# A change to a kernel

A Trainium2 kernel in raw Bass. Each change is traced through the code before it is run; then its result is given, and at the end why.

## The inputs

From the reference program:

~~~python
kernel_name = 'mk_audio_tower_d2_tok_audfeat256_r4_0c0dd4'
~~~

The reference program's inputs, by name, type and shape:

~~~text
x: float32 [64, 375, 16]
L0_tok_W: float32 [64, 256]
L0_tok_b: float32 [64]
L0_tok_gamma: float32 [64]
L0_tok_beta: float32 [64]
L0_attn_Wq: float32 [64, 64]
L0_attn_Wk: float32 [32, 64]
L0_attn_Wv: float32 [32, 64]
L0_attn_Wo: float32 [64, 64]
L0_ffn_gate_w: float32 [64, 8]
L0_ffn_gate_b: float32 [8]
L0_ffn_W1: float32 [8, 64, 128]
L0_ffn_b1: float32 [8, 128]
L0_ffn_W2: float32 [8, 128, 64]
L0_ffn_b2: float32 [8, 64]
L1_attn_x_mix: float32 [6, 64]
L1_attn_W_r: float32 [64, 64]
L1_attn_W_k: float32 [64, 64]
L1_attn_W_v: float32 [64, 64]
L1_attn_W_o: float32 [64, 64]
L1_attn_A_w: float32 [64, 64]
L1_attn_B_w: float32 [64, 64]
L1_attn_b_w: float32 [64]
L1_attn_A_a: float32 [64, 64]
L1_attn_B_a: float32 [64, 64]
L1_attn_b_a: float32 [64]
L1_attn_A_g: float32 [64, 128]
L1_attn_B_g: float32 [128, 64]
L1_attn_k_k: float32 [64]
L1_attn_k_a: float32 [64]
L1_attn_r_k: float32 [64]
L1_attn_gn_w: float32 [64]
L1_attn_gn_b: float32 [64]
L1_ffn_route_id: int32 [64]
L1_ffn_Wi: float32 [128, 64]
L1_ffn_bi: float32 [128]
L1_ffn_Wr: float32 [2, 16, 128, 128]
L1_ffn_br: float32 [2, 16, 128]
L1_ffn_Ws: float32 [2, 1, 128, 128]
L1_ffn_bs: float32 [2, 1, 128]
L1_ffn_Wo: float32 [64, 128]
L1_ffn_bo: float32 [64]
~~~

## The kernel

This version passes the check below. Parts that the changes do not touch are left out, as marked.

~~~python
import numpy as np
import concourse.bass as bass
from concourse import mybir
from contextlib import ExitStack
B, S_IN, F_IN = 64, 375, 16
PATCH, STRIDE, D = 16, 8, 64
T = (S_IN - PATCH) // STRIDE + 1
NH, NKV, HD = 8, 4, 8
E, HID = 8, 128
NR = 16
NL = 2
C = 4
PP = B // 2 // C
W = PP * T
LEVELS = (2, 4, 8, 16)
DECAY = -0.6065306597126334
SS_SCALE = 2.0 ** 20
NEG = -1.0e30
GROUPS = [
    [("tokA", 64), ("tokB", 64), ("mean", 128), ("vecs", 36)],
    [("wq", 128), ("wqr", 128), ("wk", 128), ("wkr", 128), ("wv", NKV * HD), ("cosq", T), ("sinq", T),
     ("cosk", T), ("sink", T), ("headmask", NH), ("identf", 128), ("identd", T), ("wo", 128)],
    [("gw", E), ("gb", E), ("tri", E * E), ("b1", E), ("w1", E * HID), ("w2", E * D), ("b2", 128)],
    [("Wr", 128), ("Wk", 128), ("Wvf", 128), ("Wvt", 64), ("Aw", 128), ("Bw", 128), ("Aa", 128), ("Ba", 128),
     ("Ag", 128), ("Bg", 64), ("Wo", 128), ("reset", W), ("mask4", 4 * T), ("maskL", T), ("negm1", T),
     ("negm1T", T), ("eye2", 2 * T), ("levels", len(LEVELS) * 2 * T), ("row32", 1)],
    [("Wi", 128), ("Ws", NL * 128), ("WoT", 64), ("Rb", NL * 128)],
]
COL, GROUP_OF, N_CONST = {}, {}, 0
GROUP_RANGE = []
# ... lines 31 to 36 left out
    GROUP_RANGE.append((_start, N_CONST))
VECS = ["tok_b", "gamma", "beta", "b_w", "b_a", "k_k", "k_a", "r_k", "gn_w", "gn_b", "bi", "bo",
        "eps_ln", "eps_gn", "zero", "ten_ln2", "mix0", "mix1", "mix2", "mix3", "mix4", "mix5", "eidx", "shared",
        "cw_mid", "cw_low", "rb_mid", "rb_low", "feat0", "feat1", "tok0", "tok1", "early0", "early1"]
H_, N_ = 0, W
def slot(i):
    return i * W
QBD_, KX_, VD_ = 5 * W, 8 * W, 16 * W
PB_ = VD_ + PP * 2 * NKV * 18
PT_ = PB_ + 512
XT_ = PT_ + 512
CH = T // 1 + 1
M4_, L_, TT_, U_, Y_ = slot(11), slot(9), slot(3), slot(19), slot(3)
KR_, X_, VT_, LT_, TB_, SA_ = ((slot(1), slot(17)), (slot(5), slot(7)), (slot(1), slot(17)), (slot(10), slot(15)),
                               (slot(5), slot(7)), (slot(5), slot(19)))
WG1_ = slot(19) + PP * D
ARENA = WG1_ + 2 * PP * 128
CW_ = slot(13) + 160
SEMS = """rb_steps r_steps g_steps cst0 cst1 cst2 cst3 cst4 cst_bf ids psum0 init oneka rb_split
r_id r_oh wsI
tok_mm tok_y h0 ln_mean ln_xc ln_sq ln_var ln_log ln_rs ln_out
q_mm q_mul q_sum q_bd k_mm k_mul k_sum kx v_mm vd s_mm s_max s_sub s_exp pt_mm pt_ev pv_mm o_rec att
attT_mm attT wo_mm h1
gate_mm g_sub g_exp g_cmp cw cwT_mm c_hi c_r c_mid cwT b2_mm b2_add
hid_mm gelu y_mm cwb y_mul acc
delta xi rk_mm rk vw_mm vw aw_mm aw_aa aw_sg ab_mm ab g_hid g_sig gg_mm gg cs ep em kk0 kk_sq kk_mm kk_cl kk_ln kk_rs
kk bt0 bt tk kp kt kr1 krr krb bon0 bon_mm bon vt_mm vt
m_mm m_ev lv1 tt1 ltb ttb lt32 sab x_mm x_ev t_mm t_ev u_mm u_ev y_mm2 y_ev z_mm z_ev w_mm sa o_mm o_ev
gn_a gn_b2 gn_g ro_mm h3 f_mm f_relu r_mm r_relu fo_mm fo out_done""".split()
LNS = ["lt", "l1", "l2", "l3", "gn", "l4"]
SEMS += [f"x{c}" for c in range(C)] + [f"wg{l}_{c}" for l in range(NL) for c in range(C)]
def norm_steps(k):
    return [("mean", k, 0.6), ("var", k, 0.6)]
STEPS = [("tok", 0, 1.3)] + norm_steps(0) + norm_steps(1) + [("q", 0, 1.2), ("k", 0, 1.2), ("v", 0, 1.6)]
for _i in range(PP):
    STEPS += [("s", _i, 0.8), ("t", _i, 0.4), ("pvb" if _i % 2 else "pva", _i, 0.3)]
STEPS += [("attT", 0, 0.8), ("wo", 0, 0.6)] + norm_steps(2) + [("gate", 0, 0.4), ("cwT", 0, 0.8), ("b2", 0, 0.6)]
for _i in range(E):
    STEPS += [("hid", _i, 1.2), ("y", _i, 0.8)]
STEPS += norm_steps(3) + [("rk", 0, 1.2), ("vw", 0, 1.2), ("aw", 0, 1.2), ("ab", 0, 0.6), ("gh", 0, 1.2), ("gg", 0, 0.6),
                          ("kk", 0, 0.6), ("bon", 0, 0.6), ("m", 0, 2.5), ("m", 1, 2.5),
                          ("vt", 0, 1.2)]
for _i in range(len(LEVELS)):
    STEPS += [("lx", _i, 1.3), ("lt", _i, 2.4)]
STEPS += [("u", 0, 1.8), ("y2", 0, 1.8), ("z", 0, 1.8), ("w", 0, 1.8), ("o", 0, 2.6)] + norm_steps(4)
STEPS += [("ro", 0, 0.6)] + norm_steps(5) + [("f", 0, 1.2), ("r", 0, 4.5), ("r", 1, 4.5), ("fo", 0, 0.6)]
def schedule():
    keyed, at = [], 0.0
    for n, (name, i, us) in enumerate(STEPS):
        for c in range(C):
            keyed.append((at + SKEW[c], n, c, name, i))
        at += us
    return [(name, i, c) for _, _, c, name, i in sorted(keyed)]
SKEW = (0.0, 0.0, 0.0, 0.0)
ORDER = schedule()
COUNT = {}
for _name, _i, _c in ORDER:
    COUNT[_name, _i, _c] = 1 + sum(1 for key in COUNT if key[0] == _name)
def audio_tower(nc, xT, consts, masks_bf, route, wr, out):
    fp32, bf16, i32 = mybir.dt.float32, mybir.dt.bfloat16, mybir.dt.int32
    ALU, ACT, AX = mybir.AluOpType, mybir.ActivationFunctionType, mybir.AxisListType
    ctx = ExitStack()
    with ctx:
        def sb(name, shape, dt):
            return ctx.enter_context(nc.sbuf_tensor(name, shape, dt))
        sem = {n: ctx.enter_context(nc.semaphore(n)) for n in SEMS}
        K = sb("K", [128, N_CONST], fp32)
        KB = sb("KB", [128, 128 + T + E * 128], bf16)
# ... lines 105 to 109 left out
        oneh = sb("oneh", [3 * (NR + 1), B], bf16)
        rb_split = sb("rb_split", [3 * (NR + 1), 2, NL * 128], bf16)
        smax = sb("smax", [128, C, NH], fp32)
        orec = sb("orec", [128, C, 2 * NH], fp32)
        oneka = sb("oneka", [128, 1], fp32)
        PS = ctx.enter_context(nc.psum_tensor("PS", [128, 2 * C, 512], fp32))
        def k(name, lo=0, hi=None, p0=0, p1=128):
            o, w = COL[name]
            return K[p0:p1, o + lo:o + (w if hi is None else hi)]
        def vec(name):
            o = COL["vecs"][0] + VECS.index(name)
            return K[:, o:o + 1]
        def a(c, off, n=W, p0=0, p1=128):
            return arena[p0:p1, c, off:off + n]
        def pair(ap, t=T):
            return ap.rearrange("q (p t) -> q p t", t=t)
        def bank(c, b, n=W, lo=0, p0=0, p1=128):
            return PS[p0:p1, 2 * c + b, lo:lo + n]
        def both(c, n=W):
            return PS[:, 2 * c:2 * c + 2, 0:n]
        def over_pairs(ap, n=PP):
            return ap.unsqueeze(1).broadcast_to([ap.shape[0], n, ap.shape[1]])
        def half(c, off, j, lo, n, rows=T):
            return arena[64 * j:64 * j + rows, c, off + lo:off + lo + n]
        def halves(ap):
            return ap.rearrange("q (b w) -> q b w", b=2)
        def to_bank(c, b, n, j, i, rows):
            return PS[64 * j:64 * j + rows, 2 * c + b, n * i:n * i + n]
        def m2(c):
            return a(c, M4_, 4 * W).rearrange("q (p u t) -> q p u t", u=4, t=T)[:, :, 2, :]
        def part_bf(c, i):
            return a(c, slot(i), W // 2).bitcast(bf16)
        rtmp = a(0, ARENA - 4 * B, 4 * B, 0, 1).rearrange("q (r b) -> q r b", b=B)
        identb, maskb, selb = KB[:, 0:128], KB[:, 128:128 + T], KB[:, 128 + T:]
        LN_EXP = "natural_log_exp_and_others"
        NORM_SLOTS = {p: (slot(2), slot(3)) for p in LNS}
# ... lines 146 to 148 left out
        def _(sp):
            def load_consts(g):
                lo, hi = GROUP_RANGE[g]
                sp.dma_start(K[:, lo:hi], consts[:, lo:hi]).then_inc(sem[f"cst{g}"], 16)
# ... lines 153 to 175 left out
            for c in range(C):
                sp.wait_ge(sem["fo"], c + 1)
                sp.dma_start(out[:, c * W:(c + 1) * W], a(c, slot(6))).then_inc(sem["out_done"], 16)
            sp.wait_ge(sem["out_done"], 16 * C)
        @block.gpsimd
        def _(pool):
            g = nc.gpsimd
            for c in range(C):
                g.memset(a(c, QBD_, 3 * W), 0.0)
                g.memset(a(c, VD_, PP * 2 * NKV * 18 + 512), 0.0).then_inc(sem["init"], 1)
            pool.wait_ge(sem["cst4"], 16)
            pool.wait_ge(sem["cst1"], 16)
            for l in range(NL):
                ws = k("Ws", 128 * l, 128 * l + 128)
                g.tensor_tensor(ws, ws, k("identf"), ALU.add).then_inc(sem["wsI"], 1)
            for name, i, c in ORDER:
                n = COUNT[name, i, c]
                if name == "q":
                    pool.wait_ge(sem["q_mul"], n)
                    g.tensor_tensor(a(c, slot(2)), a(c, slot(2)), a(c, slot(3)), ALU.add).then_inc(sem["q_sum"], 1)
                elif name == "k":
                    pool.wait_ge(sem["k_mul"], n)
# ... lines 198 to 210 left out
                    pool.wait_ge(sem["kk"], n)
# ... lines 212 to 234 left out
        def _(act):
            s = nc.scalar
            loaded = [None]
            def tables(name):
                if loaded[0] != name:
                    s.preload_act_table_set(name)
                    loaded[0] = name
            tables(LN_EXP)
            act.wait_ge(sem["cst0"], 16)
            for name, i, c in ORDER:
# ... lines 245 to 252 left out
                elif name == "var":
# ... lines 254 to 258 left out
                    act.wait_ge(sem["ln_log"], n)
                    s.activation(a(c, sq), a(c, sq), ACT.Exp, scale=-0.5).then_inc(sem["ln_rs"], 1)
                elif name == "q":
                    if c == 0:
                        act.wait_ge(sem["init"], C)
                    act.wait_ge(sem["q_sum"], n)
                    for j in range(2):
                        r0, r1 = 64 * j, 64 * j + 64
                        qb = a(c, QBD_, PP * 128, r0, r1).rearrange("q (p t) -> q p t", t=128)
                        last = s.copy(qb[:, :, 64 * j:64 * j + T], pair(a(c, slot(2), W, r0, r1)))
                    last.then_inc(sem["q_bd"], 1)
                elif name == "s":
                    pb = a(c, PB_, 512).rearrange("q (h t) -> q h t", t=64)[:, :, 0:T]
                    tables(LN_EXP)
                    act.wait_ge(sem["s_sub"], n)
                    s.activation(pb, pb, ACT.Exp).then_inc(sem["s_exp"], 1)
                elif name == "t":
                    act.wait_ge(sem["pt_mm"], n)
                    s.copy(a(c, PT_, 512).rearrange("q (r t) -> q r t", t=64)[:, :, 0:T],
                           bank(c, 1, 512).rearrange("q (r t) -> q r t", t=64)[:, :, 0:T]).then_inc(sem["pt_ev"], 1)
                elif name == "attT":
                    act.wait_ge(sem["attT_mm"], n)
                    s.copy(a(c, slot(4)), bank(c, 0)).then_inc(sem["attT"], 1)
                elif name == "gate":
                    tables(LN_EXP)
                    act.wait_ge(sem["g_sub"], n)
                    s.activation(a(c, slot(9), PP * E), a(c, slot(9), PP * E), ACT.Exp).then_inc(sem["g_exp"], 1)
                elif name == "cwT":
                    act.wait_ge(sem["cwT_mm"], n)
                    s.copy(part_bf(c, 10), bank(c, 1)).then_inc(sem["c_hi"], 1)
                    act.wait_ge(sem["c_r"], n)
                    s.copy(part_bf(c, 11), a(c, slot(5))).then_inc(sem["c_mid"], 1)
                elif name == "hid":
                    tables("gelu_and_others")
                    act.wait_ge(sem["hid_mm"], n)
                    s.activation(halves(a(c, slot(6), 2 * W)), both(c), ACT.Gelu,
                                 bias=k("b1", i, i + 1)).then_inc(sem["gelu"], 1)
                elif name == "y":
                    act.wait_ge(sem["y_mm"], n)
# ... lines 298 to 300 left out
                    s.copy(halves(a(c, slot(9), 2 * W)), both(c)).then_inc(sem["rk"], 1)
# ... lines 302 to 305 left out
                    s.activation(a(c, slot(12)), bank(c, 1), ACT.Tanh).then_inc(sem["vw"], 1)
# ... lines 307 to 322 left out
                    s.copy(a(c, slot(16)), bank(c, 0)).then_inc(sem["gg"], 1)
# ... lines 324 to 349 left out
                    last.then_inc(sem["vt"], 1)
# ... lines 351 to 371 left out
                    s.activation(a(c, SA_[0], 512), a(c, Y_, 512), ACT.Copy, scale=vec("tok0")).then_inc(sem["sab"], 1)
# ... lines 373 to 383 left out
        def _(dve):
# ... lines 385 to 390 left out
            def route_ids():
                rows = 3 * (NR + 1)
                dve.wait_ge(sem["ids"], 32)
                v.tensor_scalar(rtmp[:, 0, :], rid[:], 0.0, None, ALU.is_ge).then_inc(sem["r_steps"], 1)
                v.tensor_scalar(rtmp[:, 1, :], rid[:], float(NR - 1), None, ALU.is_le).then_inc(sem["r_steps"], 1)
                v.tensor_scalar(rtmp[:, 2, :], rid[:], float(-NR), None, ALU.add).then_inc(sem["r_steps"], 1)
                v.tensor_scalar(oneh[:], ridb[:], vec("eidx")[0:rows, :], vec("shared")[0:rows, :],
                                ALU.is_equal, ALU.max).then_inc(sem["r_oh"], 1)
                dve.wait_ge(sem["r_steps"], 2)
                v.tensor_tensor(rtmp[:, 3, :], rtmp[:, 0, :], rtmp[:, 1, :], ALU.mult).then_inc(sem["r_steps"], 1)
                dve.wait_ge(sem["r_steps"], 4)
                v.tensor_tensor(rtmp[:, 0, :], rtmp[:, 3, :], rtmp[:, 2, :], ALU.mult).then_inc(sem["r_steps"], 1)
                dve.wait_ge(sem["r_steps"], 5)
                v.tensor_scalar(ride[:], rtmp[:, 0, :], float(NR), None, ALU.add).then_inc(sem["r_id"], 1)
                dve.wait_ge(sem["cst4"], 16)
                rb = k("Rb", 0, NL * 128, 0, rows)
                hi, out_ = rb_split[:, 0, :], rb_split[:, 1, :]
                v.tensor_copy(hi, rb).then_inc(sem["rb_steps"], 1)
                dve.wait_ge(sem["rb_steps"], 1)
                v.scalar_tensor_tensor(out=rb, in0=hi, scalar=vec("rb_mid")[0:rows, :], in1=rb, op0=ALU.mult,
                                       op1=ALU.add).then_inc(sem["rb_steps"], 1)
                dve.wait_ge(sem["rb_steps"], 2)
                v.tensor_copy(hi, rb).then_inc(sem["rb_steps"], 1)
                dve.wait_ge(sem["rb_steps"], 3)
                v.scalar_tensor_tensor(out=out_, in0=hi, scalar=vec("rb_low")[0:rows, :], in1=rb, op0=ALU.mult,
                                       op1=ALU.add).then_inc(sem["rb_split"], 1)
            small = PP * E
            for name, i, c in ORDER:
# ... lines 419 to 455 left out
                elif name == "v":
                    if c == 0:
                        dve.wait_ge(sem["init"], C)
                    dve.wait_ge(sem["v_mm"], n)
                    for hh in range(2):
                        r0, r1 = 64 * hh, 64 * hh + 64
                        ones = a(c, VD_, PP * 2 * NKV * 18, r0, r1).rearrange("q (r u) -> q r u", u=18)
                        v.memset(ones[:, :, 9 * hh + 8:9 * hh + 9], 1.0)
                        for j in range(2):
                            vd = a(c, VD_, PP * 2 * NKV * 18, r0, r1).rearrange("q (p j g u) -> q p j g u", j=2, g=NKV,
                                                                                u=18)
                            last = v.tensor_copy(vd[:, :, j, :, 9 * hh:9 * hh + HD],
                                                 bank(c, j, PP * NKV * HD, 0, r0, r1).rearrange(
                                                     "q (p g d) -> q p g d", g=NKV, d=HD))
                    last.then_inc(sem["vd"], 1)
                    if c == 0:
                        route_ids()
                elif name == "s":
                    sc = bank(c, 0).rearrange("q (h t) -> q h t", t=T)
                    dve.wait_ge(sem["s_mm"], n)
                    v.tensor_reduce(smax[:, c, :], sc, AX.X, ALU.max).then_inc(sem["s_max"], 1)
                    dve.wait_ge(sem["s_max"], n)
                    v.tensor_tensor(a(c, PB_, 512).rearrange("q (h t) -> q h t", t=64)[:, :, 0:T], sc,
                                    smax[:, c, :].unsqueeze(2).broadcast_to([128, NH, T]),
                                    ALU.subtract).then_inc(sem["s_sub"], 1)
                elif name == "pvb":
                    o = bank(c, 0, 2 * NH * 9, W).rearrange("q (r u) -> q r u", u=9)
                    dve.wait_ge(sem["pv_mm"], n)
                    v.reciprocal(orec[:, c, :].unsqueeze(2), o[:, :, HD:HD + 1]).then_inc(sem["o_rec"], 1)
                    dve.wait_ge(sem["o_rec"], n)
                    v.tensor_tensor(a(c, slot(2) + (i - 1) * D, 2 * D).rearrange("q (r d) -> q r d", d=HD),
                                    o[:, :, 0:HD], orec[:, c, :].unsqueeze(2).broadcast_to([128, 2 * NH, HD]),
                                    ALU.mult).then_inc(sem["att"], 1)
                elif name == "wo":
                    dve.wait_ge(sem["wo_mm"], n)
                    v.tensor_tensor(a(c, H_), a(c, H_), bank(c, 1), ALU.add).then_inc(sem["h1"], 1)
                elif name == "gate":
                    if c == 0:
                        dve.wait_ge(sem["cst2"], 16)
                    lg = a(c, slot(9), small).rearrange("q (p e) -> q p e", e=E)
                    mx, sm = a(c, slot(9) + small, PP), a(c, slot(9) + 2 * small, PP)
                    cnt, cw = a(c, slot(9) + 3 * small, small), a(c, slot(9) + 4 * small, small)
                    gt, eq = a(c, slot(10), small * E), a(c, slot(12), small * E)
                    other = lg.unsqueeze(2).broadcast_to([128, PP, E, E])
                    self_ = lg.unsqueeze(3).broadcast_to([128, PP, E, E])
                    dve.wait_ge(sem["gate_mm"], n)
                    v.tensor_tensor(lg, bank(c, 0, small).rearrange("q (p e) -> q p e", e=E), over_pairs(k("gb")),
                                    ALU.add).then_inc(sem["g_steps"], 1)
                    dve.wait_ge(sem["g_steps"], 9 * (n - 1) + 1)
                    v.tensor_reduce(mx, lg, AX.X, ALU.max).then_inc(sem["g_steps"], 1)
                    dve.wait_ge(sem["g_steps"], 9 * (n - 1) + 2)
                    v.tensor_tensor(lg, lg, mx.unsqueeze(2).broadcast_to([128, PP, E]),
                                    ALU.subtract).then_inc(sem["g_sub"], 1)
                    dve.wait_ge(sem["g_exp"], n)
                    v.tensor_reduce(sm, lg, AX.X, ALU.add).then_inc(sem["g_steps"], 1)
                    dve.wait_ge(sem["g_steps"], 9 * (n - 1) + 3)
                    v.reciprocal(sm, sm).then_inc(sem["g_steps"], 1)
                    dve.wait_ge(sem["g_steps"], 9 * (n - 1) + 4)
                    v.tensor_tensor(lg, lg, sm.unsqueeze(2).broadcast_to([128, PP, E]), ALU.mult).then_inc(sem["g_steps"], 1)
                    dve.wait_ge(sem["g_steps"], 9 * (n - 1) + 5)
                    v.tensor_tensor(eq.rearrange("q (p e f) -> q p e f", e=E, f=E), other, self_,
                                    ALU.is_equal).then_inc(sem["g_cmp"], 1)
                    v.tensor_tensor(gt.rearrange("q (p e f) -> q p e f", e=E, f=E), other, self_,
                                    ALU.is_gt).then_inc(sem["g_cmp"], 1)
                    dve.wait_ge(sem["g_cmp"], 2 * n)
                    eqp = eq.rearrange("q (p r) -> q p r", r=E * E)
                    v.tensor_tensor(eqp, eqp, over_pairs(k("tri")), ALU.mult).then_inc(sem["g_steps"], 1)
                    dve.wait_ge(sem["g_steps"], 9 * (n - 1) + 6)
                    v.tensor_tensor(gt, gt, eq, ALU.add).then_inc(sem["g_steps"], 1)
                    dve.wait_ge(sem["g_steps"], 9 * (n - 1) + 7)
                    v.tensor_reduce(cnt, gt.rearrange("q (r f) -> q r f", f=E), AX.X, ALU.add).then_inc(sem["g_steps"], 1)
                    dve.wait_ge(sem["g_steps"], 9 * (n - 1) + 8)
                    v.scalar_tensor_tensor(out=cw, in0=cnt, scalar=2.0, in1=a(c, slot(9), small), op0=ALU.is_lt,
                                           op1=ALU.mult).then_inc(sem["g_steps"], 1)
                    dve.wait_ge(sem["g_steps"], 9 * n)
                    v.tensor_copy(a(c, CW_, 3 * small).rearrange("q (p r e) -> q p r e", r=3, e=E),
                                  cw.rearrange("q (p e) -> q p e", e=E).unsqueeze(2).broadcast_to(
                                      [128, PP, 3, E])).then_inc(sem["cw"], 1)
                elif name == "cwT":
                    dve.wait_ge(sem["c_hi"], n)
                    v.scalar_tensor_tensor(out=a(c, slot(5)), in0=part_bf(c, 10), scalar=vec("cw_mid"), in1=bank(c, 1),
                                           op0=ALU.mult, op1=ALU.add).then_inc(sem["c_r"], 1)
                    dve.wait_ge(sem["c_mid"], n)
                    v.scalar_tensor_tensor(out=part_bf(c, 12), in0=part_bf(c, 11), scalar=vec("cw_low"),
                                           in1=a(c, slot(5)), op0=ALU.mult, op1=ALU.add).then_inc(sem["cwT"], 1)
                elif name == "b2":
                    dve.wait_ge(sem["b2_mm"], n)
                    v.tensor_tensor(a(c, H_), a(c, H_), bank(c, 0), ALU.add).then_inc(sem["b2_add"], 1)
                elif name == "y":
                    dve.wait_ge(sem["cwb"], n)
                    if i >= 2:
                        dve.wait_ge(sem["acc"], COUNT["y", i - 2, c])
                    v.tensor_tensor(a(c, slot(3 + i % 2)), bank(c, 0), a(c, slot(8)), ALU.mult).then_inc(sem["y_mul"], 1)
                elif name == "rk":
# ... lines 550 to 552 left out
                    dve.wait_ge(sem["rk"], n)
# ... lines 554 to 573 left out
                    v.tensor_tensor(a(c, slot(3)), a(c, slot(3)), a(c, slot(4)), ALU.mult).then_inc(sem["kk"], 1)
                    dve.wait_ge(sem["kk"], n)
# ... lines 576 to 586 left out
                                           op0=ALU.mult, op1=ALU.mult).then_inc(sem["bon"], 1)
# ... lines 588 to 617 left out
                    v.tensor_scalar(a(c, SA_[1], 512), a(c, Y_, 512), vec("tok1"), None, ALU.mult).then_inc(sem["sa"], 1)
# ... lines 619 to 624 left out
                                           op1=ALU.add).then_inc(sem["fo"], 1)
        @block.tensor
        def _(pe):
            def mm(o, l, r, start=True, stop=True):
                return nc.tensor.matmul(o, l, r, start=start, stop=stop)
            def m4(c, p, u):
                return a(c, M4_ + (4 * p + u) * T, T)
            def tt(c, p, u):
                return a(c, TT_ + (2 * p + u) * T, T)
# ... lines 634 to 636 left out
            for name, i, c in ORDER:
# ... lines 638 to 650 left out
                    mm(bank(c, 0), k("mean"), a(c, src)).then_inc(sem["ln_mean"], 1)
                elif name == "var":
                    pe.wait_ge(sem["ln_sq"], COUNT["mean", i, c])
                    mm(bank(c, 1), k("mean"), a(c, NORM_SLOTS[LNS[i]][1])).then_inc(sem["ln_var"], 1)
# ... lines 655 to 671 left out
                elif name == "s":
                    if i == 0:
                        if c == 0:
                            pe.wait_ge(sem["cst_bf"], 16)
                        pe.wait_ge(sem["kx"], c + 1)
                        pe.wait_ge(sem["q_bd"], c + 1)
                        pe.wait_ge(sem["vd"], c + 1)
                    elif i % 2 == 0:
                        pe.wait_ge(sem["att"], COUNT["pvb", i - 1, c])
                    mm(bank(c, 0).rearrange("q (h t) -> q h t", t=T), identb,
                       maskb.unsqueeze(1).broadcast_to([128, NH, T]), stop=False)
                    mm(bank(c, 0), a(c, QBD_ + 128 * i, 128), a(c, KX_ + i * W), start=False).then_inc(sem["s_mm"], 1)
                elif name == "t":
                    pe.wait_ge(sem["s_exp"], n)
                    for g in range(NKV):
                        last = nc.tensor.transpose(bank(c, 1, 128, 128 * g), a(c, PB_ + 128 * g, 128), k("identf"))
                    last.then_inc(sem["pt_mm"], 1)
                elif name in ("pva", "pvb"):
                    pe.wait_ge(sem["pt_ev"], COUNT["t", i, c])
                    for g in range(NKV):
                        for j in range(2):
                            col = W + (i % 2) * NH * 9 + 18 * g
                            last = mm(PS[64 * j:64 * j + T, 2 * c, col:col + 18],
                                      a(c, PT_ + 128 * g + 64 * j, T, 0, 64 + T),
                                      a(c, VD_ + ((i * 2 + j) * NKV + g) * 18, 18, 0, 64 + T))
                    if name == "pvb":
                        last.then_inc(sem["pv_mm"], 1)
                elif name == "attT":
                    pe.wait_ge(sem["att"], COUNT["pvb", PP - 1, c])
                    for p, j in pairs:
                        last = mm(bank(c, 0, T, p * T, 64 * j, 64 * j + 64), half(c, slot(2), j, p * D, D),
                                  k("identd", 0, T, 64 * j, 64 * j + T))
                    last.then_inc(sem["attT_mm"], 1)
                elif name == "wo":
                    pe.wait_ge(sem["attT"], n)
                    mm(bank(c, 1), k("wo"), a(c, slot(4))).then_inc(sem["wo_mm"], 1)
                elif name == "gate":
                    if c == 0:
                        pe.wait_ge(sem["cst2"], 16)
                    pe.wait_ge(sem["ln_out"], COUNT["var", 2, c])
                    for p, j in pairs:
                        last = mm(to_bank(c, 0, E, j, p, T), half(c, N_, j, p * T, T, 64), k("gw", 0, E, 64 * j, 64 * j + 64))
                    last.then_inc(sem["gate_mm"], 1)
                elif name == "cwT":
                    pe.wait_ge(sem["cw"], n)
                    for p, j in pairs:
                        last = mm(to_bank(c, 1, T, j, p, 3 * E), half(c, CW_, j, 3 * p * E, 3 * E), k("identd", 0, T, 64 * j, 64 * j + T))
                    last.then_inc(sem["cwT_mm"], 1)
                elif name == "b2":
                    pe.wait_ge(sem["cwT"], n)
                    mm(bank(c, 0), k("b2"), a(c, slot(5))).then_inc(sem["b2_mm"], 1)
                elif name == "hid":
                    if i == 0:
                        pe.wait_ge(sem["b2_add"], c + 1)
                    else:
                        pe.wait_ge(sem["y_mul"], COUNT["y", i - 1, c])
                    for j in range(2):
                        last = mm(bank(c, j), k("w1", i * HID, i * HID + HID, 64 * j, 64 * j + 64), half(c, N_, j, 0, W, 64))
                    last.then_inc(sem["hid_mm"], 1)
                elif name == "y":
                    pe.wait_ge(sem["gelu"], n)
                    for j in range(2):
                        mm(bank(c, 0, W, 0, 64 * j, 64 * j + 64), k("w2", i * D, i * D + D), a(c, slot(6 + j)))
                    mm(bank(c, 1), selb[:, i * 128:i * 128 + 128], part_bf(c, 12)).then_inc(sem["y_mm"], 1)
# ... lines 736 to 741 left out
                elif name == "vw":
                    pe.wait_ge(sem["rk"], n)
                    mm(bank(c, 0), k("Wvf"), a(c, slot(6)))
                    mm(bank(c, 1), k("Aw"), a(c, slot(4))).then_inc(sem["vw_mm"], 1)
                elif name == "aw":
                    pe.wait_ge(sem["vw"], n)
# ... lines 748 to 753 left out
                    pe.wait_ge(sem["ab"], n)
# ... lines 755 to 765 left out
                    mm(bank(c, 1), k("mean"), a(c, slot(4))).then_inc(sem["kk_mm"], 1)
# ... lines 767 to 769 left out
                    mm(bank(c, 1), k("mean"), a(c, slot(8))).then_inc(sem["bon_mm"], 1)
# ... lines 771 to 773 left out
                            pe.wait_ge(sem[ready], COUNT["kk", 0, c])
# ... lines 775 to 796 left out
                        pe.wait_ge(sem["vt"], COUNT["vt", 0, c])
# ... lines 798 to 884 left out
def shape_constants():
# ... lines 886 to 890 left out
    cos = np.tile(np.cos(emb).T, (2 * NH, 1)).astype(np.float32)
    sin = np.tile(np.sin(emb).T, (2 * NH, 1)).astype(np.float32)
    sign = np.tile(np.where(np.arange(HD) < HD // 2, -1.0, 1.0), 2 * NH)[:, None].astype(np.float32)
# ... lines 894 to 899 left out
    t = np.arange(T)[None, :]
    z["identd"] = r == t
    z["mean"] = ((q[:, None] // 64) == (q[None, :] // 64)) / float(D)
    z["tri"] = np.tile((np.arange(E)[None, :] < np.arange(E)[:, None]).reshape(1, -1), (128, 1))
    z["reset"] = np.tile((np.arange(W) % T != 0)[None, :], (128, 1))
    z["mask4"] = np.concatenate([r < t, r <= t, r < t, -1.0 * (r <= t)], 1)
    z["maskL"] = (r > t) & (r < T)
# ... lines 907 to 920 left out
def kernel(**inputs):
# ... lines 922 to 927 left out
    def bd(m):
        o = np.zeros((128, 2 * m.shape[1]), np.float32)
        o[:64, :m.shape[1]] = m
        o[64:, m.shape[1]:] = m
        return o
    def dup(m):
        return np.concatenate([m, m], 0)
# ... lines 935 to 938 left out
    cst.update(
        tokA=wt[:, :128].T, tokB=wt[:, 128:].T, wq=bd(wq.T), wqr=bd(wq[rot].T), wk=bd(wk.T), wkr=bd(wk[rot].T),
        wv=dup(inp["L0_attn_Wv"].T), wo=bd(inp["L0_attn_Wo"].T), gw=dup(inp["L0_ffn_gate_w"]),
        gb=np.tile(inp["L0_ffn_gate_b"][None], (128, 1)), b1=inp["L0_ffn_b1"].T,
        w1=dup(inp["L0_ffn_W1"].transpose(1, 0, 2).reshape(D, -1)),
        w2=inp["L0_ffn_W2"].transpose(1, 0, 2).reshape(HID, -1),
# ... lines 945 to 949 left out
    b2 = np.zeros((128, 128), np.float32)
# ... lines 951 to 954 left out
        at = part * (NR + 1)
# ... lines 956 to 958 left out
    vecs = np.zeros((128, 36), np.float32)
# ... lines 960 to 970 left out
    row = np.arange(128)
# ... lines 972 to 977 left out
    for j in range(2):
        for n, rows in (("feat", D), ("tok", T), ("early", 32)):
            vecs[64 * j:64 * j + rows, VECS.index(f"{n}{j}")] = 1
    cst["vecs"] = vecs
    packed = np.zeros((128, N_CONST), np.float32)
    for n, (o, w) in COL.items():
        packed[:cst[n].shape[0], o:o + w] = cst[n]
# ... lines 985 to 993 left out
    args = [nc.dram_tensor(n, v.shape, _mybir.dt.from_np(v.dtype), kind="ExternalInput").ap() for n, v in arrays.items()]
    args.append(nc.dram_tensor("out", (128, C * W), _mybir.dt.float32, kind="ExternalOutput").ap())
# ... lines 996 to 1000 left out
~~~

## The check

Each version is built for the chip and then run in the instruction-level simulator with its race detector on. The run must end, and the outputs must be finite and agree with the reference within bounds. A version can fail by a data race, a semaphore race, a deadlock, NaN or inf, wrong values, a read of memory that it has not written, or a refusal by the build. The simulator fills memory that was never written with NaN and refuses most reads of bytes that still belong to an earlier tile. The race detector takes semaphore waits and drains, with what follows from them, as order. Queue order serves between TensorE's matmuls and transposes, except in the row-tile case below; on another engine it does not order a compute instruction's write after an earlier compute instruction's read, whatever the distance. It also counts as data races, when nothing orders them, two engines on one PSUM bank and 32-partition quadrant, reads included; two matmuls from different row tiles of one tiling mode into one bank and quadrant; and two Pool instructions in which different Q7 cores both read or both write the same 16 partitions, the cores being counted from each operand's start partition. A wait on an engine's compute instruction covers its earlier compute instructions. Most reads of SBUF or PSUM bytes last written under another tensor's name are refused, padding included.

## Change 1, to the kernel above

~~~diff
--- before.py
+++ after.py
@@ -20,7 +20,7 @@
     [("tokA", 64), ("tokB", 64), ("mean", 128), ("vecs", 36)],
     [("wq", 128), ("wqr", 128), ("wk", 128), ("wkr", 128), ("wv", NKV * HD), ("cosq", T), ("sinq", T),
      ("cosk", T), ("sink", T), ("headmask", NH), ("identf", 128), ("identd", T), ("wo", 128)],
-    [("gw", E), ("gb", E), ("tri", E * E), ("b1", E), ("w1", E * HID), ("w2", E * D), ("b2", 128)],
+    [("gw", E), ("gb", E), ("desc", E), ("b1", E), ("w1", E * HID), ("w2", E * D), ("b2", 128)],
     [("Wr", 128), ("Wk", 128), ("Wvf", 128), ("Wvt", 64), ("Aw", 128), ("Bw", 128), ("Aa", 128), ("Ba", 128),
      ("Ag", 128), ("Bg", 64), ("Wo", 128), ("reset", W), ("mask4", 4 * T), ("maskL", T), ("negm1", T),
      ("negm1T", T), ("eye2", 2 * T), ("levels", len(LEVELS) * 2 * T), ("row32", 1)],
@@ -57,7 +57,7 @@
 tok_mm tok_y h0 ln_mean ln_xc ln_sq ln_var ln_log ln_rs ln_out
 q_mm q_mul q_sum q_bd k_mm k_mul k_sum kx v_mm vd s_mm s_max s_sub s_exp pt_mm pt_ev pv_mm o_rec att
 attT_mm attT wo_mm h1
-gate_mm g_sub g_exp g_cmp cw cwT_mm c_hi c_r c_mid cwT b2_mm b2_add
+gate_mm g_sub g_exp cw cwT_mm c_hi c_r c_mid cwT b2_mm b2_add
 hid_mm gelu y_mm cwb y_mul acc
 delta xi rk_mm rk vw_mm vw aw_mm aw_aa aw_sg ab_mm ab g_hid g_sig gg_mm gg cs ep em kk0 kk_sq kk_mm kk_cl kk_ln kk_rs
 kk bt0 bt tk kp kt kr1 krr krb bon0 bon_mm bon vt_mm vt
@@ -65,29 +65,43 @@
 gn_a gn_b2 gn_g ro_mm h3 f_mm f_relu r_mm r_relu fo_mm fo out_done""".split()
 LNS = ["lt", "l1", "l2", "l3", "gn", "l4"]
 SEMS += [f"x{c}" for c in range(C)] + [f"wg{l}_{c}" for l in range(NL) for c in range(C)]
-def norm_steps(k):
-    return [("mean", k, 0.6), ("var", k, 0.6)]
-STEPS = [("tok", 0, 1.3)] + norm_steps(0) + norm_steps(1) + [("q", 0, 1.2), ("k", 0, 1.2), ("v", 0, 1.6)]
-for _i in range(PP):
-    STEPS += [("s", _i, 0.8), ("t", _i, 0.4), ("pvb" if _i % 2 else "pva", _i, 0.3)]
-STEPS += [("attT", 0, 0.8), ("wo", 0, 0.6)] + norm_steps(2) + [("gate", 0, 0.4), ("cwT", 0, 0.8), ("b2", 0, 0.6)]
-for _i in range(E):
-    STEPS += [("hid", _i, 1.2), ("y", _i, 0.8)]
-STEPS += norm_steps(3) + [("rk", 0, 1.2), ("vw", 0, 1.2), ("aw", 0, 1.2), ("ab", 0, 0.6), ("gh", 0, 1.2), ("gg", 0, 0.6),
-                          ("kk", 0, 0.6), ("bon", 0, 0.6), ("m", 0, 2.5), ("m", 1, 2.5),
-                          ("vt", 0, 1.2)]
-for _i in range(len(LEVELS)):
-    STEPS += [("lx", _i, 1.3), ("lt", _i, 2.4)]
-STEPS += [("u", 0, 1.8), ("y2", 0, 1.8), ("z", 0, 1.8), ("w", 0, 1.8), ("o", 0, 2.6)] + norm_steps(4)
-STEPS += [("ro", 0, 0.6)] + norm_steps(5) + [("f", 0, 1.2), ("r", 0, 4.5), ("r", 1, 4.5), ("fo", 0, 0.6)]
 def schedule():
-    keyed, at = [], 0.0
-    for n, (name, i, us) in enumerate(STEPS):
+    order = []
+    def stage(*steps):
+        for name, i in steps:
+            order.extend((name, i, c) for c in range(C))
+    def norm(k):
+        stage(("mean", k), ("var", k))
+    stage(("tok", 0))
+    norm(0)
+    norm(1)
+    stage(("q", 0), ("k", 0), ("v", 0), ("s", 0), ("e", 0))
+    for i in range(PP):
         for c in range(C):
-            keyed.append((at + SKEW[c], n, c, name, i))
-        at += us
-    return [(name, i, c) for _, _, c, name, i in sorted(keyed)]
-SKEW = (0.0, 0.0, 0.0, 0.0)
+            order.append(("t", i, c))
+            if i < PP - 1:
+                order.append(("s", i + 1, c))
+            order.append(("pvb" if i % 2 else "pva", i, c))
+            if i < PP - 1:
+                order.append(("e", i + 1, c))
+    stage(("attT", 0), ("wo", 0))
+    norm(2)
+    stage(("gate", 0))
+    order.append(("top2", 0, 0))
+    stage(("cwT", 0), ("cw2", 0), ("b2", 0))
+    for i in range(E):
+        stage(("hid", i), ("y", i))
+    norm(3)
+    stage(("rk", 0), ("vw", 0), ("aw", 0), ("ab", 0), ("gh", 0), ("gg", 0), ("kk", 0), ("bon", 0), ("m", 0), ("m", 1),
+          ("vt", 0))
+    for i in range(len(LEVELS)):
+        stage(("lx", i), ("lt", i))
+    stage(("u", 0), ("y2", 0), ("z", 0), ("w", 0), ("o", 0))
+    norm(4)
+    stage(("ro", 0))
+    norm(5)
+    stage(("f", 0), ("r", 0), ("r", 1), ("fo", 0))
+    return order
 ORDER = schedule()
 COUNT = {}
 for _name, _i, _c in ORDER:
@@ -137,6 +151,8 @@
             return PS[64 * j:64 * j + rows, 2 * c + b, n * i:n * i + n]
         def m2(c):
             return a(c, M4_, 4 * W).rearrange("q (p u t) -> q p u t", u=4, t=T)[:, :, 2, :]
+        def gate(r, n=C * PP * E):
+            return a(0, slot(14) + C * PP * E * r, n)
         def part_bf(c, i):
             return a(c, slot(i), W // 2).bitcast(bf16)
         rtmp = a(0, ARENA - 4 * B, 4 * B, 0, 1).rearrange("q (r b) -> q r b", b=B)
@@ -267,10 +283,10 @@
                         qb = a(c, QBD_, PP * 128, r0, r1).rearrange("q (p t) -> q p t", t=128)
                         last = s.copy(qb[:, :, 64 * j:64 * j + T], pair(a(c, slot(2), W, r0, r1)))
                     last.then_inc(sem["q_bd"], 1)
-                elif name == "s":
+                elif name == "e":
                     pb = a(c, PB_, 512).rearrange("q (h t) -> q h t", t=64)[:, :, 0:T]
                     tables(LN_EXP)
-                    act.wait_ge(sem["s_sub"], n)
+                    act.wait_ge(sem["s_sub"], COUNT["s", i, c])
                     s.activation(pb, pb, ACT.Exp).then_inc(sem["s_exp"], 1)
                 elif name == "t":
                     act.wait_ge(sem["pt_mm"], n)
@@ -279,13 +295,14 @@
                 elif name == "attT":
                     act.wait_ge(sem["attT_mm"], n)
                     s.copy(a(c, slot(4)), bank(c, 0)).then_inc(sem["attT"], 1)
-                elif name == "gate":
+                elif name == "top2":
                     tables(LN_EXP)
                     act.wait_ge(sem["g_sub"], n)
-                    s.activation(a(c, slot(9), PP * E), a(c, slot(9), PP * E), ACT.Exp).then_inc(sem["g_exp"], 1)
+                    s.activation(gate(0), gate(0), ACT.Exp).then_inc(sem["g_exp"], 1)
                 elif name == "cwT":
                     act.wait_ge(sem["cwT_mm"], n)
                     s.copy(part_bf(c, 10), bank(c, 1)).then_inc(sem["c_hi"], 1)
+                elif name == "cw2":
                     act.wait_ge(sem["c_r"], n)
                     s.copy(part_bf(c, 11), a(c, slot(5))).then_inc(sem["c_mid"], 1)
                 elif name == "hid":
@@ -489,52 +506,54 @@
                 elif name == "wo":
                     dve.wait_ge(sem["wo_mm"], n)
                     v.tensor_tensor(a(c, H_), a(c, H_), bank(c, 1), ALU.add).then_inc(sem["h1"], 1)
-                elif name == "gate":
-                    if c == 0:
-                        dve.wait_ge(sem["cst2"], 16)
-                    lg = a(c, slot(9), small).rearrange("q (p e) -> q p e", e=E)
-                    mx, sm = a(c, slot(9) + small, PP), a(c, slot(9) + 2 * small, PP)
-                    cnt, cw = a(c, slot(9) + 3 * small, small), a(c, slot(9) + 4 * small, small)
-                    gt, eq = a(c, slot(10), small * E), a(c, slot(12), small * E)
-                    other = lg.unsqueeze(2).broadcast_to([128, PP, E, E])
-                    self_ = lg.unsqueeze(3).broadcast_to([128, PP, E, E])
-                    dve.wait_ge(sem["gate_mm"], n)
-                    v.tensor_tensor(lg, bank(c, 0, small).rearrange("q (p e) -> q p e", e=E), over_pairs(k("gb")),
-                                    ALU.add).then_inc(sem["g_steps"], 1)
-                    dve.wait_ge(sem["g_steps"], 9 * (n - 1) + 1)
-                    v.tensor_reduce(mx, lg, AX.X, ALU.max).then_inc(sem["g_steps"], 1)
-                    dve.wait_ge(sem["g_steps"], 9 * (n - 1) + 2)
-                    v.tensor_tensor(lg, lg, mx.unsqueeze(2).broadcast_to([128, PP, E]),
-                                    ALU.subtract).then_inc(sem["g_sub"], 1)
-                    dve.wait_ge(sem["g_exp"], n)
-                    v.tensor_reduce(sm, lg, AX.X, ALU.add).then_inc(sem["g_steps"], 1)
-                    dve.wait_ge(sem["g_steps"], 9 * (n - 1) + 3)
-                    v.reciprocal(sm, sm).then_inc(sem["g_steps"], 1)
-                    dve.wait_ge(sem["g_steps"], 9 * (n - 1) + 4)
-                    v.tensor_tensor(lg, lg, sm.unsqueeze(2).broadcast_to([128, PP, E]), ALU.mult).then_inc(sem["g_steps"], 1)
-                    dve.wait_ge(sem["g_steps"], 9 * (n - 1) + 5)
-                    v.tensor_tensor(eq.rearrange("q (p e f) -> q p e f", e=E, f=E), other, self_,
-                                    ALU.is_equal).then_inc(sem["g_cmp"], 1)
-                    v.tensor_tensor(gt.rearrange("q (p e f) -> q p e f", e=E, f=E), other, self_,
-                                    ALU.is_gt).then_inc(sem["g_cmp"], 1)
-                    dve.wait_ge(sem["g_cmp"], 2 * n)
-                    eqp = eq.rearrange("q (p r) -> q p r", r=E * E)
-                    v.tensor_tensor(eqp, eqp, over_pairs(k("tri")), ALU.mult).then_inc(sem["g_steps"], 1)
-                    dve.wait_ge(sem["g_steps"], 9 * (n - 1) + 6)
-                    v.tensor_tensor(gt, gt, eq, ALU.add).then_inc(sem["g_steps"], 1)
-                    dve.wait_ge(sem["g_steps"], 9 * (n - 1) + 7)
-                    v.tensor_reduce(cnt, gt.rearrange("q (r f) -> q r f", f=E), AX.X, ALU.add).then_inc(sem["g_steps"], 1)
-                    dve.wait_ge(sem["g_steps"], 9 * (n - 1) + 8)
-                    v.scalar_tensor_tensor(out=cw, in0=cnt, scalar=2.0, in1=a(c, slot(9), small), op0=ALU.is_lt,
-                                           op1=ALU.mult).then_inc(sem["g_steps"], 1)
-                    dve.wait_ge(sem["g_steps"], 9 * n)
-                    v.tensor_copy(a(c, CW_, 3 * small).rearrange("q (p r e) -> q p r e", r=3, e=E),
-                                  cw.rearrange("q (p e) -> q p e", e=E).unsqueeze(2).broadcast_to(
-                                      [128, PP, 3, E])).then_inc(sem["cw"], 1)
+                elif name == "top2":
+                    dve.wait_ge(sem["cst2"], 16)
+                    dve.wait_ge(sem["gate_mm"], C)
+                    steps = [0]
+                    def step(instruction):
+                        steps[0] += 1
+                        instruction.then_inc(sem["g_steps"], 1)
+                        dve.wait_ge(sem["g_steps"], steps[0])
+                    def rows(r):
+                        return gate(r).rearrange("q (r e) -> q r e", e=E)
+                    def chunks(ap):
+                        return ap.rearrange("q (c p e) -> q c p e", c=C, e=E)
+                    def wide(ap):
+                        return ap.unsqueeze(2).broadcast_to([128, C * PP, E])
+                    prob, equal, first, rest = rows(0), rows(1), rows(2), rows(3)
+                    top = gate(4, C * PP)
+                    desc = k("desc").unsqueeze(1).broadcast_to([128, C * PP, E])
+                    logits = PS.rearrange("q (c b) n -> q c b n", b=2)[:, :, 0, 0:small].rearrange(
+                        "q c (p e) -> q c p e", e=E)
+                    step(v.tensor_tensor(chunks(gate(0)), logits,
+                                         k("gb").unsqueeze(1).unsqueeze(1).broadcast_to([128, C, PP, E]), ALU.add))
+                    step(v.tensor_reduce(top, prob, AX.X, ALU.max))
+                    v.tensor_tensor(prob, prob, wide(top), ALU.subtract).then_inc(sem["g_sub"], 1)
+                    dve.wait_ge(sem["g_exp"], 1)
+                    step(v.tensor_reduce(top, prob, AX.X, ALU.add))
+                    step(v.reciprocal(top, top))
+                    step(v.tensor_tensor(prob, prob, wide(top), ALU.mult))
+                    for source, taken in ((prob, first), (rest, equal)):
+                        step(v.tensor_reduce(top, source, AX.X, ALU.max))
+                        step(v.tensor_tensor(equal, source, wide(top), ALU.is_equal))
+                        step(v.tensor_tensor(equal, equal, desc, ALU.mult))
+                        step(v.tensor_reduce(top, equal, AX.X, ALU.max))
+                        step(v.tensor_tensor(taken, equal, wide(top), ALU.is_equal))
+                        if taken is first:
+                            step(v.scalar_tensor_tensor(out=rest, in0=first, scalar=-2.0, in1=prob, op0=ALU.mult,
+                                                        op1=ALU.add))
+                    step(v.tensor_tensor(equal, equal, first, ALU.add))
+                    for cc in range(C):
+                        def thrice(r):
+                            return gate(r)[:, cc * small:(cc + 1) * small].rearrange(
+                                "q (p e) -> q p e", e=E).unsqueeze(2).broadcast_to([128, PP, 3, E])
+                        v.tensor_tensor(a(cc, CW_, 3 * small).rearrange("q (p r e) -> q p r e", r=3, e=E), thrice(1),
+                                        thrice(0), ALU.mult).then_inc(sem["cw"], 1)
                 elif name == "cwT":
                     dve.wait_ge(sem["c_hi"], n)
                     v.scalar_tensor_tensor(out=a(c, slot(5)), in0=part_bf(c, 10), scalar=vec("cw_mid"), in1=bank(c, 1),
                                            op0=ALU.mult, op1=ALU.add).then_inc(sem["c_r"], 1)
+                elif name == "cw2":
                     dve.wait_ge(sem["c_mid"], n)
                     v.scalar_tensor_tensor(out=part_bf(c, 12), in0=part_bf(c, 11), scalar=vec("cw_low"),
                                            in1=a(c, slot(5)), op0=ALU.mult, op1=ALU.add).then_inc(sem["cwT"], 1)
@@ -676,18 +695,20 @@
                         pe.wait_ge(sem["kx"], c + 1)
                         pe.wait_ge(sem["q_bd"], c + 1)
                         pe.wait_ge(sem["vd"], c + 1)
-                    elif i % 2 == 0:
-                        pe.wait_ge(sem["att"], COUNT["pvb", i - 1, c])
+                    else:
+                        pe.wait_ge(sem["s_sub"], COUNT["s", i - 1, c])
                     mm(bank(c, 0).rearrange("q (h t) -> q h t", t=T), identb,
                        maskb.unsqueeze(1).broadcast_to([128, NH, T]), stop=False)
                     mm(bank(c, 0), a(c, QBD_ + 128 * i, 128), a(c, KX_ + i * W), start=False).then_inc(sem["s_mm"], 1)
                 elif name == "t":
-                    pe.wait_ge(sem["s_exp"], n)
+                    pe.wait_ge(sem["s_exp"], COUNT["e", i, c])
                     for g in range(NKV):
                         last = nc.tensor.transpose(bank(c, 1, 128, 128 * g), a(c, PB_ + 128 * g, 128), k("identf"))
                     last.then_inc(sem["pt_mm"], 1)
                 elif name in ("pva", "pvb"):
                     pe.wait_ge(sem["pt_ev"], COUNT["t", i, c])
+                    if i >= 2 and i % 2 == 0:
+                        pe.wait_ge(sem["att"], COUNT["pvb", i - 1, c])
                     for g in range(NKV):
                         for j in range(2):
                             col = W + (i % 2) * NH * 9 + 18 * g
@@ -718,7 +739,7 @@
                         last = mm(to_bank(c, 1, T, j, p, 3 * E), half(c, CW_, j, 3 * p * E, 3 * E), k("identd", 0, T, 64 * j, 64 * j + T))
                     last.then_inc(sem["cwT_mm"], 1)
                 elif name == "b2":
-                    pe.wait_ge(sem["cwT"], n)
+                    pe.wait_ge(sem["c_r"], n)
                     mm(bank(c, 0), k("b2"), a(c, slot(5))).then_inc(sem["b2_mm"], 1)
                 elif name == "hid":
                     if i == 0:
@@ -729,6 +750,8 @@
                         last = mm(bank(c, j), k("w1", i * HID, i * HID + HID, 64 * j, 64 * j + 64), half(c, N_, j, 0, W, 64))
                     last.then_inc(sem["hid_mm"], 1)
                 elif name == "y":
+                    if i == 0:
+                        pe.wait_ge(sem["cwT"], n)
                     pe.wait_ge(sem["gelu"], n)
                     for j in range(2):
                         mm(bank(c, 0, W, 0, 64 * j, 64 * j + 64), k("w2", i * D, i * D + D), a(c, slot(6 + j)))
@@ -900,7 +923,7 @@
     t = np.arange(T)[None, :]
     z["identd"] = r == t
     z["mean"] = ((q[:, None] // 64) == (q[None, :] // 64)) / float(D)
-    z["tri"] = np.tile((np.arange(E)[None, :] < np.arange(E)[:, None]).reshape(1, -1), (128, 1))
+    z["desc"] = np.tile(float(E) - np.arange(E)[None, :], (128, 1))
     z["reset"] = np.tile((np.arange(W) % T != 0)[None, :], (128, 1))
     z["mask4"] = np.concatenate([r < t, r <= t, r < t, -1.0 * (r <= t)], 1)
     z["maskL"] = (r > t) & (r < T)
~~~

### Trace

1. Hunks in order.
- GROUPS: `tri` (64 columns) becomes `desc` (8); SEMS drops `g_cmp`.
- Schedule: new steps `e`, `top2`, `cw2`. Per chunk the order is `t(i)`, `s(i+1)`, `pva/pvb(i)`, `e(i+1)`.
- `gate(r)`: scratch in chunk 0's arena from `slot(14)`.
- ScalarE: the Exp moves from `s` to `e`; the gate Exp moves to `top2`; the `c_mid` copy moves to `cw2`.
- VectorE: `top2` replaces the per-chunk `gate`, reads bank 0 of all chunks, writes `CW_` of all chunks; the `cwT` increment moves to `cw2`.
- TensorE: `s` waits on `s_sub` instead of `att`; `t` waits on `COUNT["e"]`; even `pva` gains the `att` wait; `b2` waits on `c_r`; `y` at i=0 waits on `cwT`.
- `shape_constants`: `desc` = 8..1.

2. Numbers. T = 359//8 + 1 = 45, PP = 8, W = 360, small = 64. `bank(c, 0)` is PSUM bank 2c. Scores occupy columns 0..359 on 128 partitions. The PV outputs occupy `W + (i % 2)*72 + 18*g`: columns 360..431 for `pva`, 432..503 for `pvb`. They land in the same bank 2c, on partitions 0..44 and 64..108, which touch all four quadrants.

3. Counts. Inside the loop, for fixed i the chunks run 0..3, so each of `s`, `e`, `t` has COUNT = 4i + c + 1. `pvb(i,c)` has 4*(i//2) + c + 1. `s_exp` is now incremented in `e` order, and `t` waits for `COUNT["e", i, c]`, the matching value. `s_sub` follows `s` order, and `e` waits for `COUNT["s", i, c]`. The counts match.

4. Queues, first trip.
- TensorE: `s(0,0..3)`, then `t(0,0)`, `s(1,0)`, `pva(0,0)`, `t(0,1)`, and so on.
- VectorE: `s(0,0..3)`, `s(1,0)`, `s(1,1)`, and so on.
- ScalarE: `e(0,0..3)`, `t(0,0)`, `e(1,0)`, `t(0,1)`, and so on.

Is there a cycle? TensorE `s(1,0)` needs `s_sub >= 1`, which VectorE gives after `s_mm >= 1`. `pva(0,0)` needs `pt_ev >= 1`, and ScalarE `t(0,0)` stands before `e(1,0)` and needs only `pt_mm >= 1`. `e(1,0)` needs `s_sub >= 5`, which follows `s_mm >= 5` from `s(1,0)`, already issued. Every wait points to an earlier entry of ORDER, so there is no deadlock.

5. Is `PB_` overwritten too early? VectorE `s(1,0)` writes `PB_` after `s_mm >= 5`. The transposes `t(0,0)` that read `PB_` precede `s(1,0)` on TensorE, and a wait on an engine's compute instruction covers its earlier compute instructions. `t(0,0)` itself waited for `s_exp >= 1`, so the Exp is finished too. That chain orders the write.

6. Is bank 2c+1 or `PT_` reused too early? `t(1,0)` writes bank 1 after `pva(0,0)`, which waited `pt_ev >= 1`. ScalarE `t(1,0)` rewrites `PT_` after `pt_mm >= 5`, which covers `pva(0,0)`'s reads. Both hold.

7. Does `pva(0,0)` share bank 0 with another engine? TensorE runs `s(1,0)` and increments `s_mm` to 5. VectorE is then released:
`dve.wait_ge(sem["s_mm"], n)`, `v.tensor_reduce(smax[:, c, :], sc, ...)`, then the subtract reading `sc`, which is `bank(c, 0)` on 128 partitions.

TensorE's next entry is `pva(0,0)`. Its only wait is `pe.wait_ge(sem["pt_ev"], COUNT["t", i, c])`, value 1, since `i >= 2` is false. It then writes `PS[64*j:64*j+45, 0, 360..431]`.

`pt_ev = 1` comes from ScalarE `t(0,0)`. That copy follows `e(0,3)`, which waited `s_sub >= 4`. So TensorE knows of VectorE only up to `s(0,3)`, while the reads of `s(1,0)` end at `s_sub = 5`. In the other direction, VectorE's reads wait on `s_mm = 5`, which precedes `pva(0,0)` and so does not cover it.

In the passing order `pva(i)` came after `t(i)`, which followed `s_sub` of the same i, and before `s(i+1)`, so bank 0 had one user at a time. Now a TensorE write and two VectorE reads of bank 0, all quadrants, are unordered. The Trainium skill, "PSUM — Partial Sum Buffer", states that a different address in the same bank and quadrant still collides, so the disjoint columns do not help. The check counts this pair as a data race.

8. Middle trip, i=1 to 2, chunk 0.
- VectorE order is `s(2,0)` then `pvb(1,0)`. TensorE `pvb(1,0)` waits `pt_ev >= 5` only and again writes bank 0 while `s(2,0)` is read.
- TensorE `s(3,0)` waits `s_sub >= 9`, which does not cover VectorE `pvb(1,0)`, placed after `s(2,0)`. But `pva(2,0)` is issued after `s(3,0)`, so its `att >= 1` wait comes too late for `s(3,0)`. `t(2,0)` waits `s_exp >= 9`, again tied only to `s_sub = 9`. One longer route remains: `t(1,1)`…`pvb(1,3)` wait on `pt_ev` up to 8, and ScalarE `t(1,3)` follows `e(2,2)`, which waited `s_sub >= 11`. VectorE `s(2,2)` follows `pvb(1,0)`, so chunk 0 is covered. For chunk 3, `pt_ev = 11` follows `e(3,1)` with `s_sub >= 14`, which is after `pvb(1,3)`. This second suspicion closes.
- The `start` of `s(i+1)` clears written-bits, not data, and each PV matmul starts its own group, so the `pva` results survive.

9. Last trip, i=7: there is no `s(8)`, so `pvb(7,c)` has bank 2c to itself. The conflict of step 7 occurs for i = 0..6 on every chunk.

10. `top2` scratch. `gate(r)` is at 5040 + 256r, and `top` ends at 6096. `CW_` spans 4840..5032, so the two do not overlap. The range overlays the tail of `KX_` and the head of `VD_` (from 5760), whose TensorE readers precede `gate_mm >= 4`. `rest` is written before its first read, in the first pass.

11. `top2` values. The `logits` read has one PSUM input and spans banks 0, 2, 4, 6. The gate matmuls write only 45 rows per half, and the other rows hold finite earlier results, such as the 128-partition `mean` output. `equal * desc` with max picks the lowest index on ties. `rest = prob - 2*first` pushes the winner below zero. `equal + first` is the top-2 mask, and `cw` counts 1..4 in chunk order. After the `g_sub` subtract, the rewrite of `top` waits on `g_exp`, which follows `g_sub`.

12. `b2` on `c_r`. `slot(5)` is complete at `c_r`, and `cw2` only reads it. `b2` writes bank 2c, last read by `top2`, which the `cw` wait covers. `y(0,c)` waits `cwT >= c+1` before reading `part_bf(c, 12)`. `hid(0,c)` writes bank 2c+1 after `b2_add`, later on VectorE than `c_r`. All are ordered.

13. Parts of `kernel` and `shape_constants` are left out; the finding does not rest on them.

14. Weighing. Steps 3 to 6, 8 and 10 to 12 close. Step 7 is a missing order on every schedule, met on the first attention trip, ahead of all gate code. The forecast is a PSUM bank conflict between `pva(0,0)` and VectorE's reads of the `s(1,0)` scores.

Verdict before the run: it fails with a data race (chance of passing: 4 in 100).

### Result

The version failed with a data race.

~~~text
PsumBankConflict: PSUM bank conflict (core 0): DVE READ(PS) and the earlier PE WRITE(PS) both use PSUM bank 0, partitions 0-31, and nothing orders them: the earlier instruction is PE instruction #197 and engine DVE is only synchronized with PE instructions through #190.
Prior Instruction I-3946 :  PE Matmult out=[dt.float32@PS_set+414:[[4096, 45], [1, 18]]] in=[dt.float32@arena_set+5814:[[37600, 109], [1, 18]], dt.float32@arena_set+7808:[[37600, 109], [1, 45]]] start_tensor_calc=True stop_tensor_calc=True tile_size=(128, 64) tile_position=(0, 0) 
Current Instruction I-3034 : DVE TensorReduce wait:S[s_mm]>=5 out=[dt.float32@smax_set:[[32, 128], [1, 8]]] in=[dt.float32@PS_set:[[4096, 128], [45, 8], [1, 45]]] op=AluOpType.max axis=AxisListType.X  update:S[s_max]++1
~~~

## Trying a fix

Step 7 found this fault. PE #197 is `pva(0,0)`'s matmul for g=3, j=0, at column 360 + 54 = 414. DVE's `TensorReduce` waits `s_mm` >= 5, which covers PE only through #190. A repair must hold each PV group until `s_sub` counts `s(i+1,c)`, for `pva` and `pvb` alike.

~~~diff
--- before.py
+++ after.py
@@ -708,4 +708,6 @@
                 elif name in ("pva", "pvb"):
                     pe.wait_ge(sem["pt_ev"], COUNT["t", i, c])
+                    if i < PP - 1:
+                        pe.wait_ge(sem["s_sub"], COUNT["s", i + 1, c])
                     if i >= 2 and i % 2 == 0:
                         pe.wait_ge(sem["att"], COUNT["pvb", i - 1, c])
~~~

The subtract is the last VectorE read of the scores, so its count releases bank 2c before any PV write, for i = 0 to 6. No cycle appears: `s(i+1,c)` and all earlier entries are already issued on TensorE when it waits. At i = 7 the `s_exp` chain covers the reads. The remaining risk is a second fault hidden in `top2` or left-out lines; the printed gate slots and counts close. Chance of passing: 88 in 100.

The patched version passed the check.

The run confirms that the added `s_sub` wait removes the reported conflict and brings no deadlock; the patched version was not run on a chip. The patch cures the fault. It gives up the overlap of a chunk's PV matmuls with VectorE's reads of that chunk's next scores. "A repair must hold each PV group" is too strong: i = 7 needs no new wait, and issuing `s(i+1)` after PV, as before the change, would also mend it, if `s` at even i also got back its wait on `att`, which keeps it behind VectorE's reads in `pvb`.

## Why change 1 failed

The deciding rule is in the Trainium skill, "PSUM — Partial Sum Buffer": two engines must not use one bank and quadrant at once, even at disjoint columns. In the original kernel the same PV lines stood before `s(i+1)` on TensorE, so VectorE's `s_mm` wait covered them.

A chip could be harmed too, if the two overlap in time: by that page, an overlap raises `PSUM_COLLISION` and the colliding reads mostly return wrong data (not run).

The trace in hindsight. Step 7 decided it, by the real cause. Two wordings need care. Step 4's "earlier entry" should be "the same or an earlier entry", since VectorE's `s(1,0)` waits on `s_mm` from that very entry. Step 14's "close" fits only the second suspicion of step 8, because its first bullet stays open. The conflict of `pvb(1,0)` there is the same fault on a later trip, and the wait added for `pva` and `pvb` closes it too. The failing run stopped before `top2`, so it settled nothing about steps 10 to 12. The patched version ran through that code unchanged and passed, which bears those steps out in the simulator. Step 11's "finite earlier results" still rests on the `mean` step, whose wait and `src` are left out.

To carry over. When a schedule change issues the next trip's matmul ahead of the current trip's last one, list for each PSUM bank and quadrant the TensorE writes issued after the increment that releases another engine's read. Each must be ordered after that read, for example by a wait on it or through a chain of other waits, or be issued before that increment, as in the original kernel, or go to a different bank or quadrant; disjoint columns do not separate them.
